# A change to a kernel

A Trainium2 kernel in raw Bass. Each change is traced through the code before it is run; then its result is given, and at the end why.

## The inputs

From the reference program:

~~~python
kernel_name = 'mk_cond_seq_d4_seqx_r8_1be322'
~~~

The reference program's inputs, by name, type and shape:

~~~text
x: float32 [32, 32, 128]
itok_B_0_2: int32 [32]
itok_B_0_15: int32 [32]
condB_gatescore: float32 [32]
condB_safetyscore: float32 [32]
L0_cond_w1_nr: float32 [128, 128]
L0_cond_b1_nr: float32 [128]
L0_cond_w2_nr: float32 [128, 128]
L0_cond_b2_nr: float32 [128]
L0_cond_w1_tsr: float32 [128, 128]
L0_cond_b1_tsr: float32 [128]
L0_cond_w2_tsr: float32 [128, 128]
L0_cond_b2_tsr: float32 [128]
L0_cond_w1_sr: float32 [128, 256]
L0_cond_b1_sr: float32 [256]
L0_cond_w2_sr: float32 [256, 128]
L0_cond_b2_sr: float32 [128]
L0_cond_w3_sr: float32 [128, 128]
L0_cond_b3_sr: float32 [128]
L0_cond_gamma: float32 [128]
L0_cond_beta: float32 [128]
L1_cond_down_W: float32 [32, 128]
L1_cond_down_b: float32 [32]
L1_cond_up_W: float32 [128, 32]
L1_cond_up_b: float32 [128]
L1_cond_expert_W: float32 [16, 32, 32]
L1_cond_expert_b: float32 [16, 32]
L1_cond_domain_emb: float32 [16, 32]
L1_cond_ln_gamma: float32 [128]
L1_cond_ln_beta: float32 [128]
L2_cond_Wq: float32 [128, 128]
L2_cond_bq: float32 [128]
L2_cond_Wk: float32 [128, 128]
L2_cond_bk: float32 [128]
L2_cond_Wv: float32 [128, 128]
L2_cond_bv: float32 [128]
L2_cond_Wo: float32 [128, 128]
L2_cond_bo: float32 [128]
L2_cond_W1: float32 [128, 512]
L2_cond_b1: float32 [512]
L2_cond_W2: float32 [512, 128]
L2_cond_b2: float32 [128]
L2_cond_gamma1: float32 [128]
L2_cond_beta1: float32 [128]
L2_cond_gamma2: float32 [128]
L2_cond_beta2: float32 [128]
L3_cond_U: float32 [128, 32]
L3_cond_V: float32 [128, 32]
L3_cond_safety_bias: float32 [128]
L3_cond_gate_w1: float32 [32, 128]
L3_cond_gate_b1: float32 [32]
L3_cond_gate_w2: float32 [1, 32]
L3_cond_gate_b2: float32 [1]
L3_cond_resp_w: float32 [128, 32]
L3_cond_resp_b: float32 [128]
~~~

## The kernel

This version passes the check below. Parts that the changes do not touch are left out, as marked.

~~~python
from contextlib import ExitStack
import numpy as np
import concourse.bass as bass
from concourse import mybir
F32 = mybir.dt.float32
BF16 = mybir.dt.bfloat16
F16 = mybir.dt.float16
I32 = mybir.dt.int32
ALU = mybir.AluOpType
ACT = mybir.ActivationFunctionType
AX = mybir.AxisListType
P = 128
S = 32
B = 32
NH = 16
DH = P // NH
A = 32
E = 16
EX = E + 2
R = 32
Q = 4
NT = 2
HT = B * S // NT
HB = B // NT
FF = 4
# ... lines 26 to 31 stand in the diff
COLS = ["b1_nr", "b1_tsr", "b1_sr0", "b1_sr1", "b2_sr", "gamma0", "beta0", "down_b",
        "gamma2a", "beta2a", "bq", "bk", "bv", "gamma2", "beta2", "f0", "f1", "f2", "f3",
# ... lines 34 to 36 left out
COL = {n: i for i, n in enumerate(COLS)}
ROWS = ["gamma0", "beta0", "up_b", "gamma1", "beta1", "bo", "b2", "resp_b", "safety_bias"]
ROW = {n: i for i, n in enumerate(ROWS)}
def build(nc, src, out_dram):
    with ExitStack() as ctx:
        def sb(name, cols, dt=F32, rows=P):
            return ctx.enter_context(nc.sbuf_tensor(name, [rows, cols], dt))
        def sem(name):
            return ctx.enter_context(nc.semaphore(name))
        def view(t, off, dims, p0=0, rows=P):
            a = t[p0:p0 + rows, off:off + 1]
            return bass.AP(a.tensor, a.offset, [list(a.ap[0])] + [list(d) for d in dims])
        xF = sb("xF", NT * HT)
        xT = sb("xT", NT * HT)
        w0 = sb("w0", 9 * P)
        col = sb("col", len(COLS))
        rows = sb("rows", len(ROWS) * P)
# ... lines 54 to 67 stand in the diff
        respw = exp_pack[:, A * A + 3 * P:A * A + 4 * P]
        identb = bf_pack[:, 0:P]
        maskl = bf_pack[:, P:2 * P]
        maskr = bf_pack[:, 2 * P:2 * P + S]
# ... lines 72 to 74 left out
        headmask = col[:, COL["head0"]:COL["head0"] + Q]
        keymask = col[:, COL["quad0"]:COL["quad0"] + Q]
        cidx = col[0:3, COL["branch"]:COL["branch"] + 1]
        ids = sb("ids", B, rows=EX)
# ... lines 79 to 83 left out
        half_pos = sb("half_pos", 1, rows=2 * R)
# ... lines 85 to 99 left out
        a0T = [sb(f"a0T{t}", HT) for t in range(NT)]
        tmp = [sb(f"tmp{t}", HT) for t in range(NT)]
        hid = [sb(f"hid{t}", P) for t in range(NT)]
        hid2 = [sb(f"hid2{t}", P) for t in range(NT)]
# ... lines 104 to 115 stand in the diff
        exT = [sb(f"exT{t}", Q * HT) for t in range(NT)]
# ... lines 117 to 130 left out
        smod = sb("smod", 8)
# ... lines 132 to 150 stand in the diff
        m3 = sb("m3", P)
        filler = sb("filler", HT, BF16)
        S_ = [ctx.enter_context(nc.psum_tensor(f"S{i}", [P, 512], F32)) for i in range(4)]
        B0 = ctx.enter_context(nc.psum_tensor("B0", [P, 512], F32))
# ... lines 155 to 161 stand in the diff
            "onehot_ready", "chosen_ready", "expert_picked", "expbd_ready",
            "zeroed", "halves_ready", "rowsums_ready", "vones_ready", "ids_step",
            "pre_ready", "h_ready", "pre_z", "z_ready", "y0_ready",
# ... lines 165 to 188 stand in the diff
        def _(sp):
            def load(dst, what, key):
                sp.dma_start(dst, src[what]).then_inc(ld[key], 16)
            load(w0[:, 0:4 * P], "w0a", "w0")
            load(xF[:, 0:HT], "xFa", "x0")
            load(col[:], "col", "col")
            load(id_pack[:], "ids", "ids")
# ... lines 196 to 201 stand in the diff
            load(w1[:], "w1", "w1")
            load(rows[:], "rows", "rows")
# ... lines 204 to 212 left out
        def _(pe):
            mm = nc.tensor.matmul
# ... lines 215 to 217 left out
            def keep_warm(bank, k, *free):
# ... lines 219 to 235 stand in the diff
                for o8 in range(A // Q):
                    mm(B2[:, B * o8:B * o8 + B], expw[:, o8 * P:(o8 + 1) * P], onehot[:],
                       start=True, stop=True)
                for k in range(2):
                    i = mm(B2[:, 256:256 + B], expbe[:, k * P:(k + 1) * P], onehot[:],
                           start=(k == 0), stop=(k == 1))
                i.then_inc(s["expert_picked"], 1)
# ... lines 243 to 257 left out
            def L0_second(t, *free):
# ... lines 259 to 262 left out
                mm(B0[:], view(offb, 2, [(0, P)], rows=3),
                   view(other, t * HB, [(1, HB), (0, S)], rows=3), start=True, stop=False,
                   skip_group_check=True)
                pe.wait_ge(s["h_ready"], 4 * t + 2)
                for k in range(2):
# ... lines 268 to 280 stand in the diff
                       start=(c == 0), stop=False, skip_group_check=True)
                    mm(o, hnr[t][:, tok], w0[:, 4 * P:5 * P], start=False, stop=False,
                       skip_group_check=True)
                    mm(o, htsr[t][:, tok], w0[:, 5 * P:6 * P], start=False, stop=False,
                       skip_group_check=True)
            def L0_third_sr(t):
                pe.wait_ge(s["z_ready"], t + 1)
                for c in range(Q):
                    tok = slice(c * P, (c + 1) * P)
                    i = mm(B1[:, tok], zsr[t][:, tok], w0[:, 8 * P:9 * P], start=False, stop=True,
                           skip_group_check=True)
                i.then_inc(s["y0_ready"], 1)
            def to_F(what, t, *free):
                source, done, signal = {"a": (n, ln[0]["n"], "aF_pre"),
                                        "h": (n, ln[2]["n"], "hF_pre"),
                                        "c": (cT, s["ctx_ready"], "cF_pre"),
# ... lines 297 to 303 stand in the diff
                                            source[t][:, c * P:(c + 1) * P], ident[:])
                i.then_inc(s[signal], 1)
            def L1_down(t, *free):
                after(free)
                if t == 0:
                    pe.wait_ge(ld["w1"], 16)
                pe.wait_ge(s["aF_ready"], t + 1)
                for c in range(Q):
                    i = mm(S_[0][c * A:(c + 1) * A, 0:P], w1[:, 0:A], aF[t][:, c * P:(c + 1) * P],
                           start=True, stop=True)
                i.then_inc(s["hid_pre"], 1)
            def L1_expert(t, *free):
# ... lines 316 to 319 left out
                for j in range(Q):
                    sl = slice(j * S, (j + 1) * S)
# ... lines 322 to 324 left out
                i.then_inc(s["hid2_pre"], 1)
# ... lines 326 to 332 stand in the diff
                pe.wait_ge(ld["w2"], 16)
                pe.wait_ge(s["hF_ready"], t + 1)
                mm(B0[:], w2[:, 0:P], hF[t][:], start=True, stop=True).then_inc(s["q_pre"], 1)
            def keys(t, *free):
                after(free)
                pe.wait_ge(ld["w2"], 16)
                pe.wait_ge(s["hF_ready"], t + 1)
                mm(B1[:], w2[:, P:2 * P], hF[t][:], start=True, stop=True).then_inc(s["k_pre"], 1)
            def values(t, *free):
                after(free)
                pe.wait_ge(ld["w2"], 16)
# ... lines 344 to 371 stand in the diff
                   start=False, stop=True, skip_group_check=True).then_inc(s["s_sub"], 1)
            def context(t, r, *free):
                after(free)
                pe.wait_ge(s["v_ready"], t + 1)
# ... lines 376 to 393 left out
            def ff_in(t, k, *free):
                after(free)
                pe.wait_ge(ld["w3"], 16)
                pe.wait_ge(s["fF_ready"], t + 1)
                mm(S_[k][:], w3[:, k * P:(k + 1) * P], fF[t][:], start=True, stop=True)\
                    .then_inc(s["ff_pre"], 1)
# ... lines 400 to 426 left out
            def response(t, *free):
                after(free)
                pe.wait_ge(s["oF_ready"], t + 1)
                pe.wait_ge(s["gs_mc"], 4)
                for c in range(Q):
                    sl = slice(c * P, (c + 1) * P)
                    i = mm(B0[:, sl], oF[t][:, sl], m3[:], start=True, stop=True)
# ... lines 434 to 440 stand in the diff
                                    (G[:, 0:P], basisR, respw), (G[:, 0:P], basisT, t2))[k]
                mm(out, left[:], right[:], start=True, stop=True).then_inc(s["gs_m"], 1)
# ... lines 443 to 566 stand in the diff
            ff_out(1, 3)
# ... lines 568 to 577 left out
        @block.scalar
# ... lines 579 to 589 stand in the diff
                    .then_inc(s["zeroed"], 1)
            def modulation():
                act.wait_ge(ld["col"], 16)
# ... lines 593 to 609 left out
            def evac_a(t):
                evac_n("aF_pre", "aF_ready", t, aF[t][:], "gamma0", "beta0")
            def evac_h(t):
                evac_n("hF_pre", "hF_ready", t, hF[t][:], "gamma2a", "beta2a")
# ... lines 614 to 619 left out
            def evac_o(t):
                act.wait_ge(s["oF_pre"], t + 1)
                nc.scalar.copy(oF[t][:], B2[:]).then_inc(s["oF_ready"], 1)
# ... lines 623 to 626 left out
            def evac_q(t):
                act.wait_ge(s["q_pre"], t + 1)
                nc.scalar.activation(q32[t][:], B0[:], ACT.Identity, bias=c_("bq"))\
                    .then_inc(s["q_ready"], 1)
            def evac_k(t):
# ... lines 632 to 649 stand in the diff
                nc.scalar.activation(ex[t][:, r * HT:(r + 1) * HT], S_[r][:], ACT.Exp,
                                     scale=float(DH) ** -0.5).then_inc(s["ex_ready"], 1)
# ... lines 652 to 655 left out
            def gate_relu(t):
                act.wait_ge(s["h1_pre"], t + 1)
                nc.scalar.activation(view(h1[t], 0, [(S, HB), (1, S)], rows=R),
                                     view(G, 0, [(1, HB), (0, S)], rows=R), ACT.Relu,
                                     bias=c_("gate_b1", 0, R),
                                     scale=1.0 / S).then_inc(s["h1_ready"], 1)
            def gate_tanh(t):
                act.wait_ge(s["gate_pre"], t + 1)
                if t == 0:
                    act.wait_ge(s["gb_ready"], 1)
# ... lines 666 to 749 stand in the diff
            evac_o(1)
            gate_relu(1)
            gate_tanh(1)
# ... lines 753 to 771 stand in the diff
                v = ve[:, t * Q:(t + 1) * Q]
                nc.gpsimd.tensor_scalar(v, view(mv, t * Q * 2 + 1, [(2, Q)]), EPS, None, ALU.add)\
                    .then_inc(ln[i]["ve"], 1)
                pool.wait_ge(ln[i]["ve"], t + 1)
                nc.gpsimd.tensor_tensor(rstd[:, t * Q:(t + 1) * Q], v, half_neg[:, 0:Q], ALU.pow)\
                    .then_inc(ln[i]["rstd"], 1)
# ... lines 778 to 806 left out
            def row_sums():
# ... lines 808 to 814 left out
                nc.gpsimd.tensor_tensor(rsb[:], rows[:, ROW["resp_b"] * P:(ROW["resp_b"] + 1) * P],
# ... lines 816 to 897 stand in the diff
                for c in range(Q):
                    v.bn_stats(st[:, (t * Q + c) * 6:(t * Q + c + 1) * 6],
                               source[:, c * P:(c + 1) * P]).then_inc(ln[i]["stats"], 1)
# ... lines 901 to 957 left out
            def hidden2(t):
                dve.wait_ge(s["hid2_pre"], t + 1)
                dve.wait_ge(s["expbd_ready"], 5)
                v.tensor_tensor(view(hid2[t], 0, [(S, Q), (1, S)]),
                                view(S_[1], 0, [(S, Q), (1, S)]),
                                view(expb, t * Q, [(1, Q), (0, S)]), ALU.add)\
                    .then_inc(s["hid2_ready"], 1)
# ... lines 965 to 971 stand in the diff
                    dve.wait_ge(ld["rows"], 16)
                v.tensor_tensor(q4(tmp[t]), q4(n[t]), bc(rows, ROW["gamma1"]), ALU.mult)\
                    .then_inc(s["a1_tmp"], 1)
                dve.wait_ge(s["a1_tmp"], t + 1)
                v.tensor_tensor(q4(a1T[t]), q4(tmp[t]), bc(rows, ROW["beta1"]), ALU.add)\
                    .then_inc(s["a1_ready"], 1)
# ... lines 978 to 992 stand in the diff
                dve.wait_ge(s["s_ready"], 4 * t + r + 1)
                v.tensor_reduce(mx[t][:, r * HB:(r + 1) * HB], view(S_[r], 0, [(S, HB), (1, S)]),
                                AX.X, ALU.max, negate=True).then_inc(s["mx_ready"], 1)
            def turn(t, r):
                sl = slice(r * HT, (r + 1) * HT)
# ... lines 998 to 1011 left out
            def sum_x1(t):
                dve.wait_ge(s["wo_ready"], t + 1)
                dve.wait_ge(s["a1bo_ready"], t + 1)
                v.tensor_tensor(x1[t][:], B0[:], a1bo[t][:], ALU.add).then_inc(s["x1_ready"], 1)
# ... lines 1016 to 1027 left out
            def evac_pool(t):
                dve.wait_ge(s["pool_pre"], t + 1)
                v.tensor_copy(pool_s[t][:], G[:, 0:HB]).then_inc(s["pooled"], 1)
# ... lines 1031 to 1039 left out
            def final(t):
                dve.wait_ge(s["r_ready"], t + 1)
                dve.wait_ge(s["stren_ready"], t + 1)
                for c in range(Q):
                    sl = slice(c * P, (c + 1) * P)
                    k = t * Q + c
# ... lines 1046 to 1187 stand in the diff
            final(0)
# ... lines 1189 to 1193 left out
def layout(i):
# ... lines 1195 to 1213 left out
        return np.repeat(a.reshape(8, Q), S, axis=1).T
# ... lines 1215 to 1232 left out
    rows = {"gamma0": "L0_gamma", "beta0": "L0_beta", "up_b": "L1_up_b", "gamma1": "L1_ln_gamma",
            "beta1": "L1_ln_beta", "bo": "L2_bo", "b2": "L2_b2", "resp_b": "L3_resp_b",
            "safety_bias": "L3_safety_bias"}
    out["rows"] = c(np.broadcast_to(np.concatenate([f[rows[k]] for k in ROWS]), (P, len(ROWS) * P)))
    eye = np.eye(A, dtype=np.float32).reshape(1, A * A)
    none = np.zeros((2, A), np.float32)
    emb = f["L1_domain_emb"]
    expert = np.zeros((R, A * A + 4 * P), np.float32)
    expert[:EX, :A * A] = np.concatenate([f["L1_expert_W"].reshape(E, A * A), eye, eye], 0)
    expert[:EX, A * A:A * A + P] = np.tile(np.concatenate([f["L1_expert_b"], none], 0), Q)
    expert[:EX, A * A + P:A * A + 2 * P] = np.tile(np.concatenate([emb, emb[-1:], emb[:1]], 0), Q)
    expert[:3, A * A + 2 * P:A * A + 3 * P] = [f["L0_b2_nr"], f["L0_b2_tsr"], f["L0_b3_sr"]]
    expert[:, A * A + 3 * P:] = f["L3_resp_w"].T
# ... lines 1246 to 1258 stand in the diff
    bf[:, 2 * P:2 * P + S] = np.where(np.arange(S)[None] > p[:, None] % S, MASKED, 0.0)
# ... lines 1260 to 1274 left out
~~~

## The check

Each version is built for the chip and then run in the instruction-level simulator with its race detector on. The run must end, and the outputs must be finite and agree with the reference within bounds. A version can fail by a data race, a semaphore race, a deadlock, NaN or inf, wrong values, a read of memory that it has not written, or a refusal by the build. The simulator fills memory that was never written with NaN and refuses most reads of bytes that still belong to an earlier tile.

## Change 1, to the kernel above

~~~diff
--- before.py
+++ after.py
@@ -26,6 +26,7 @@
 HD = A + Q
 EPS = 1e-5
 GS_EPS = 1e-8
+GS_SKIP = 1e30
 OFF = -1e9
 MASKED = -1e30
 L0_ORDER = (2, 3, 0, 1)
@@ -54,14 +55,15 @@
         w1 = sb("w1", A + Q * P + A)
         w2 = sb("w2", 4 * P)
         w3 = sb("w3", 2 * FF * P)
-        gs_pack = sb("gs_pack", 2 * P + 2 * R)
+        gs_pack = sb("gs_pack", 4 * R + P)
+        ident = sb("ident", P)
         exp_pack = sb("exp_pack", A * A + 4 * P, rows=R)
         bf_pack = sb("bf_pack", 2 * P + S + 3, BF16)
         id_pack = sb("id_pack", 2 * B, I32, rows=EX)
-        ident = gs_pack[:, 0:P]
-        uv = gs_pack[0:2 * R, P:2 * P]
-        gsneg = gs_pack[0:2 * R, 2 * P:2 * P + R]
-        gsdiag = gs_pack[0:2 * R, 2 * P + R:2 * P + 2 * R]
+        gs_cols = gs_pack[:, 0:2 * R]
+        gs_eps = gs_pack[0:2 * R, 2 * R:3 * R]
+        gs_eye = gs_pack[0:2 * R, 3 * R:4 * R]
+        uvT = gs_pack[0:2 * R, 4 * R:4 * R + P]
         expw = exp_pack[0:EX, 0:A * A]
         expbe = exp_pack[0:EX, A * A:A * A + 2 * P]
         b2c = exp_pack[0:3, A * A + 2 * P:A * A + 3 * P]
@@ -104,12 +106,7 @@
         a1T = [sb(f"a1T{t}", HT) for t in range(NT)]
         hF = [sb(f"hF{t}", HT) for t in range(NT)]
         q32, k32 = hnr, htsr
-        qh = [sb(f"qh{t}", HT, F16) for t in range(NT)]
-        ql = [sb(f"ql{t}", HT, F16) for t in range(NT)]
-        kh = [sb(f"kh{t}", HT, F16) for t in range(NT)]
-        kl = [sb(f"kl{t}", HT, F16) for t in range(NT)]
-        qbh = [sb(f"qbh{t}", Q * HT, F16) for t in range(NT)]
-        qbl = [sb(f"qbl{t}", Q * HT, F16) for t in range(NT)]
+        qb = [sb(f"qb{t}", Q * HT) for t in range(NT)]
         vbd = [sb(f"vbd{t}", HB * Q * HD) for t in range(NT)]
         mx = [sb(f"mx{t}", Q * HB, BF16) for t in range(NT)]
         ex = [sb(f"ex{t}", Q * HT) for t in range(NT)]
@@ -132,19 +129,21 @@
         smod4 = sb("smod4", 8)
         stren = sb("stren", 8)
         res = y
-        gsq = sb("gsq", P, rows=2 * R)
-        gsjunk = sb("gsjunk", P, rows=2 * R)
-        gsn2 = sb("gsn2", R, rows=2 * R)
-        gsn = sb("gsn", R, rows=2 * R)
-        gsne = sb("gsne", R, rows=2 * R)
+        gsw = sb("gsw", 2 * R, rows=2 * R)
+        gsb = [sb(f"gsb{k}", R + 1, rows=2 * R) for k in range(2)]
+        gss = sb("gss", R, rows=2 * R)
+        gsu = sb("gsu", R, rows=2 * R)
         gsr = sb("gsr", R, rows=2 * R)
-        gsr2 = sb("gsr2", R, rows=2 * R)
-        minus_two = sb("minus_two", 1, rows=2 * R)
         gsc = sb("gsc", R, rows=2 * R)
         gsf = sb("gsf", R, rows=2 * R)
-        gsd = sb("gsd", R + 1, rows=2 * R)
-        uo = sb("uo", P, rows=R)
-        vo = sb("vo", P, rows=R)
+        gse = sb("gse", R, rows=2 * R)
+        gsjunk = sb("gsjunk", R, rows=2 * R)
+        gsn = sb("gsn", 4, rows=2 * R)
+        gst = sb("gst", R, rows=2 * R)
+        gstT = sb("gstT", R, rows=2 * R)
+        uov = sb("uov", 2 * P, rows=R)
+        uo = uov[:, 0:P]
+        vo = uov[:, P:2 * P]
         basisT = sb("basisT", P)
         basisR = sb("basisR", P, rows=R)
         t2 = sb("t2", P)
@@ -155,7 +154,7 @@
         B1 = ctx.enter_context(nc.psum_tensor("B1", [P, 512], F32))
         B2 = ctx.enter_context(nc.psum_tensor("B2", [P, 512], F32))
         G = ctx.enter_context(nc.psum_tensor("G", [P, 512], F32))
-        ld = {k: sem("ld_" + k) for k in ("ids", "col", "bf", "w0", "x0", "w0b", "gs", "expert",
+        ld = {k: sem("ld_" + k) for k in ("ids", "col", "bf", "w0", "x0", "w0b", "gs", "ident", "expert",
                                           "x1", "xT", "w1", "rows", "w2", "w3")}
         s = {k: sem(k) for k in (
             "filler_ready",
@@ -165,24 +164,26 @@
             "y0_sum", "y1_sum", "x1_ready", "a0_tmp", "a0T_ready",
             "aF_pre", "aF_ready", "hF_pre", "hF_ready", "fF_pre", "fF_ready",
             "hid_pre", "hid_ready", "hid2_pre", "hid2_ready", "up_ready", "a1_tmp", "a1_ready",
-            "q_pre", "k_pre", "q_ready", "k_ready", "qh_ready", "kh_ready", "ql_ready", "q_split", "k_split",
+            "q_pre", "k_pre", "q_ready", "k_ready", "q_split",
             "v_pre", "v_ready", "s_ready", "mx_ready", "s_sub", "ex_ready", "exT_ready",
             "pv_ready", "rden_ready", "ctx_ready", "cF_pre", "cF_ready", "wo_ready",
             "a1bo_ready", "xd_tmp", "xd_ready",
             "ff_pre", "g_ready", "ff_ready", "u_ready", "o_ready", "oF_pre", "oF_ready",
             "pool_pre", "pooled", "h1_pre", "h1_ready", "gate_pre", "gate_act", "mod_ready", "stren_step",
             "stren_ready", "resp_ready", "r_ready", "res_ready", "stored", "gb_ready",
-            "gs_q", "gs_sq", "gs_n", "gs_ne", "gs_c", "gs_rec", "gs_f", "gs_col",
-            "gs_d", "gs_uv", "gs_m", "gs_mc",
+            "gs_gram", "gs_w", "gs_row", "gs_root", "gs_den", "gs_rec", "gs_fac", "gs_two", "gs_sym",
+            "gs_tri", "gs_res", "gs_norm", "gs_nroot", "gs_nden", "gs_nrec", "gs_scaled", "gs_turned",
+            "gs_q", "gs_uv", "gs_m", "gs_mc",
         )}
         ln = [{k: sem(f"ln{i}_{k}") for k in ("stats", "mv", "ve", "rstd", "n")}
               for i in range(4)]
         ln_source = [y, y, a1T, x1]
         def stepper(one):
             state = [0]
-            def gs():
-                one(state[0])
-                state[0] += 1
+            def gs(n):
+                for _ in range(n):
+                    one(state[0])
+                    state[0] += 1
             return gs
         block = ctx.enter_context(nc.Block())
         @block.sync
@@ -196,6 +197,7 @@
             load(bf_pack[:], "bf", "bf")
             load(w0[:, 4 * P:9 * P], "w0b", "w0b")
             load(gs_pack[:], "gs", "gs")
+            load(ident[:], "ident", "ident")
             load(exp_pack[:], "expert", "expert")
             load(xF[:, HT:2 * HT], "xFb", "x1")
             load(xT[:], "xT", "xT")
@@ -219,17 +221,19 @@
                 after(free)
                 for _ in range(k):
                     mm(bank[:], filler[:, 0:P], filler[:], start=True, stop=True)
-            def gs_step(i):
-                if i == 0:
-                    pe.wait_ge(ld["gs"], 16)
-                else:
-                    pe.wait_ge(s["gs_col"], i)
+            def gs_gram():
+                pe.wait_ge(ld["gs"], 16)
                 for k in range(2):
                     half = slice(k * R, (k + 1) * R)
-                    j = mm(G[half, 0:P], view(ident, k * R + i, [(0, R)], k * R, R), uv[half, :],
+                    j = mm(G[half, 0:R], gs_cols[:, half], gs_cols[:, half], start=True, stop=True)
+                j.then_inc(s["gs_gram"], 1)
+            def gs_basis():
+                pe.wait_ge(s["gs_turned"], 1)
+                for k in range(2):
+                    half = slice(k * R, (k + 1) * R)
+                    j = mm(G[0:R, k * P:(k + 1) * P], gstT[half, :], uvT[half, :],
                            start=True, stop=True)
                 j.then_inc(s["gs_q"], 1)
-            gs = stepper(gs_step)
             def pick_experts():
                 pe.wait_ge(ld["expert"], 16)
                 pe.wait_ge(s["onehot_ready"], 1)
@@ -268,13 +272,13 @@
                     i = mm(B0[:], w0[:, (6 + k) * P:(7 + k) * P], hsr[t][:, k * HT:(k + 1) * HT],
                            start=False, stop=(k == 1), skip_group_check=True)
                 i.then_inc(s["pre_z"], 1)
-            def L0_third(t, *free):
+            def L0_third(t, c0, c1, *free):
                 after(free)
                 pe.wait_ge(ld["w0b"], 16)
                 pe.wait_ge(ld["expert"], 16)
                 pe.wait_ge(s["chosen_ready"], 2)
                 pe.wait_ge(s["h_ready"], 4 * t + 4)
-                for c in range(Q):
+                for c in range(c0, c1):
                     tok = slice(c * P, (c + 1) * P)
                     o = B1[:, tok]
                     mm(o, chosen[:, (t * Q + c) * P:(t * Q + c + 1) * P], b2c[:],
@@ -297,7 +301,7 @@
                                         "f": (n, ln[3]["n"], "fF_pre"),
                                         "o": (oT, s["o_ready"], "oF_pre")}[what]
                 after(free)
-                pe.wait_ge(ld["gs"], 16)
+                pe.wait_ge(ld["ident"], 16)
                 pe.wait_ge(done, t + 1)
                 for c in range(Q):
                     i = nc.tensor.transpose(B2[:, c * P:(c + 1) * P],
@@ -326,7 +330,7 @@
             def L1_up(t, *free):
                 after(free)
                 pe.wait_ge(s["hid2_ready"], t + 1)
-                mm(B1[:], hid2[t][:], w1[:, A:A + Q * P], start=True, stop=True)\
+                mm(G[:], hid2[t][:], w1[:, A:A + Q * P], start=True, stop=True)\
                     .then_inc(s["up_ready"], 1)
             def queries(t, *free):
                 after(free)
@@ -344,28 +348,27 @@
                 pe.wait_ge(s["hF_ready"], t + 1)
                 for b in range(HB):
                     for h in range(Q):
-                        i = mm(S_[3][h * S:(h + 1) * S, b * A:(b + 1) * A],
+                        i = mm(G[h * S:(h + 1) * S, b * A:(b + 1) * A],
                                hF[t][:, b * S:(b + 1) * S],
                                view(w2, 2 * P + h * DH, [(A, Q), (1, DH)]), start=True, stop=True)
                 i.then_inc(s["v_pre"], 1)
-            def scores(t, r, *free):
+            def scores(t, *free):
                 after(free)
                 pe.wait_ge(ld["bf"], 16)
-                rows_ = slice(r * A, (r + 1) * A)
-                mm(S_[r][:], maskl[rows_, :], view(maskr, 0, [(0, HB), (1, S)], r * A, A),
-                   start=True, stop=False, skip_group_check=True)
+                for r in range(Q):
+                    rows_ = slice(r * A, (r + 1) * A)
+                    mm(S_[r][:], maskl[rows_, :], view(maskr, 0, [(0, HB), (1, S)], r * A, A),
+                       start=True, stop=False, skip_group_check=True)
                 pe.wait_ge(s["q_split"], t + 1)
-                pe.wait_ge(s["k_split"], t + 1)
+                pe.wait_ge(s["k_ready"], t + 1)
                 for b in range(HB):
-                    qs = qbh[t][rows_, b * P:(b + 1) * P]
-                    qsl = qbl[t][rows_, b * P:(b + 1) * P]
                     sl = slice(b * S, (b + 1) * S)
-                    o = S_[r][:, sl]
-                    mm(o, qs, kh[t][rows_, sl], start=False, stop=False, skip_group_check=True)
-                    mm(o, qs, kl[t][rows_, sl], start=False, stop=False, skip_group_check=True)
-                    i = mm(o, qsl, kh[t][rows_, sl], start=False, stop=(b == HB - 1),
-                           skip_group_check=True)
-                i.then_inc(s["s_ready"], 1)
+                    for r in range(Q):
+                        rows_ = slice(r * A, (r + 1) * A)
+                        i = mm(S_[r][:, sl], qb[t][rows_, b * P:(b + 1) * P], k32[t][rows_, sl],
+                               start=False, stop=(b == HB - 1), skip_group_check=True)
+                        if b == HB - 1:
+                            i.then_inc(s["s_ready"], 1)
             def subtract(t, r):
                 pe.wait_ge(s["mx_ready"], 4 * t + r + 1)
                 mm(S_[r][:], identb[:], view(mx[t], r * HB, [(1, HB), (0, S)]),
@@ -434,7 +437,7 @@
                 i.then_inc(s["resp_ready"], 1)
             def gs_matrix(k):
                 if k == 0:
-                    pe.wait_ge(s["gs_uv"], 2)
+                    pe.wait_ge(s["gs_uv"], 1)
                 else:
                     pe.wait_ge(s["gs_mc"], k)
                 out, left, right = ((G[:, 0:P], vo, uo), (G[0:R, 0:P], uo[:, 0:R], vo),
@@ -443,124 +446,84 @@
             pe.wait_ge(s["filler_ready"], 1)
             keep_warm(S_[0], 8)
             L0_first(0, 0)
-            gs()
+            gs_gram()
             L0_first(0, 1)
             L0_first(0, 2)
             L0_first(0, 3)
-            gs()
             L0_second(0)
-            L0_third(0)
-            gs()
+            pick_experts()
+            L0_third(0, 0, Q)
             L0_third_sr(0)
             L0_first(1, 0, ("h_ready", 1))
             L0_first(1, 1, ("h_ready", 2))
-            gs()
             L0_first(1, 2, ("h_ready", 3))
-            pick_experts()
-            gs()
             L0_first(1, 3, ("h_ready", 4))
+            to_F("a", 0, ("expbd_ready", 5))
             L0_second(1, ("z_ready", 1))
-            gs()
-            L0_third(1, ("y0_sum", 1))
-            gs()
-            to_F("a", 0, ("expbd_ready", 5))
+            L1_down(0, ("h_ready", 5))
+            L0_third(1, 0, 1, ("y0_sum", 1))
+            L1_expert(0, ("h_ready", 6))
+            L0_third(1, 1, 3)
+            L1_up(0, ("gs_w", 2))
+            L0_third(1, 3, Q)
             L0_third_sr(1)
-            L1_down(0, ("h_ready", 5))
-            gs()
-            L1_expert(0, ("h_ready", 6))
-            keep_warm(B0, 1, ("z_ready", 2))
-            L1_up(0, ("y0_sum", 2))
-            gs()
-            keep_warm(B0, 9, ("z_ready", 2))
-            gs()
+            keep_warm(S_[3], 8, ("h_ready", 8))
             to_F("a", 1, ("aF_ready", 1))
-            keep_warm(S_[3], 6, ("h_ready", 8))
-            gs()
             L1_down(1, ("hid_ready", 1))
             L1_expert(1, ("hid2_ready", 1))
             L1_up(1, ("y1_sum", 1))
-            gs()
-            keep_warm(S_[2], 5, ("h_ready", 7))
             to_F("h", 0, ("aF_ready", 2))
-            gs()
             queries(0, ("z_ready", 2))
-            keys(0, ("y1_sum", 2))
-            gs()
-            values(0, ("h_ready", 8))
-            gs()
-            scores(0, 0, ("hid_ready", 2))
-            keep_warm(S_[2], 5, ("h_ready", 7))
-            gs()
-            scores(0, 1, ("hid2_ready", 2))
-            scores(0, 2, ("h_ready", 7))
-            gs()
+            keys(0, ("y0_sum", 2))
+            values(0, ("y1_sum", 2))
+            keep_warm(S_[3], 3, ("h_ready", 8))
+            scores(0, ("hid_ready", 2), ("hid2_ready", 2), ("h_ready", 8))
+            to_F("h", 1, ("hF_ready", 1))
+            queries(1, ("q_ready", 1))
+            keys(1, ("k_ready", 1))
             subtract(0, 0)
-            scores(0, 3, ("v_ready", 1))
-            to_F("h", 1, ("hF_ready", 1))
-            gs()
             subtract(0, 1)
             subtract(0, 2)
             subtract(0, 3)
-            queries(1, ("q_ready", 1))
-            gs()
-            keys(1, ("k_ready", 1))
-            values(1, ("ex_ready", 4))
-            gs()
+            values(1, ("v_ready", 1))
             context(0, 0, ("q_ready", 2), ("k_ready", 2))
-            scores(1, 0, ("ex_ready", 1))
-            keep_warm(B2, 1, ("hF_ready", 2))
-            gs()
             context(0, 1)
+            scores(1, ("ex_ready", 4))
             context(0, 2)
             context(0, 3)
-            gs()
-            scores(1, 1, ("ex_ready", 2))
             to_F("c", 0, ("hF_ready", 2))
-            gs()
-            scores(1, 2, ("ex_ready", 3))
             subtract(1, 0)
             subtract(1, 1)
-            gs()
+            subtract(1, 2)
+            subtract(1, 3)
             wo(0, ("ctx_ready", 1))
-            scores(1, 3, ("v_ready", 2))
-            gs()
+            keep_warm(B2, 2, ("cF_ready", 1))
             context(1, 0, ("x1_ready", 1), ("ctx_ready", 1))
             context(1, 1)
-            subtract(1, 2)
-            subtract(1, 3)
-            keep_warm(B2, 6, ("cF_ready", 1))
             context(1, 2)
-            gs()
             context(1, 3)
             keep_warm(B2, 3, ("cF_ready", 1))
             to_F("f", 0, ("cF_ready", 1))
-            gs()
-            keep_warm(S_[0], 2, ("ex_ready", 5))
             ff_in(0, 0, ("ex_ready", 5))
             to_F("c", 1, ("fF_ready", 1))
             ff_in(0, 1, ("ex_ready", 6))
-            gs()
             wo(1, ("ctx_ready", 2))
             ff_in(0, 2, ("ex_ready", 7))
             ff_in(0, 3, ("ex_ready", 8))
-            gs()
             ff_out(0, 0, ("ctx_ready", 2))
             ff_out(0, 1)
             ff_out(0, 2)
             ff_out(0, 3)
-            gs()
-            keep_warm(B2, 8, ("cF_ready", 2))
             to_F("f", 1, ("cF_ready", 2))
-            gs()
             ff_in(1, 0, ("g_ready", 1))
             ff_in(1, 1, ("g_ready", 2))
-            gs()
+            to_F("o", 0, ("fF_ready", 2))
+            ff_in(1, 2, ("g_ready", 3))
+            ff_in(1, 3, ("g_ready", 4))
+            gs_basis()
             ff_out(1, 0, ("u_ready", 1))
-            ff_in(1, 2, ("g_ready", 3))
-            to_F("o", 0, ("fF_ready", 2))
+            gs_matrix(0)
             ff_out(1, 1)
-            gs_matrix(0)
-            ff_in(1, 3, ("g_ready", 4))
             gs_matrix(1)
             ff_out(1, 2)
             gs_matrix(2)
@@ -579,11 +542,6 @@
         def _(act):
             def c_(name, r0=0, r1=P):
                 return col[r0:r1, COL[name]:COL[name] + 1]
-            def gs_step(i):
-                act.wait_ge(s["gs_q"], i + 1)
-                nc.scalar.activation(gsq[:], G[0:2 * R, 0:P], ACT.Square,
-                                     accum_out=gsn2[:, i:i + 1]).then_inc(s["gs_sq"], 1)
-            gs = stepper(gs_step)
             act.wait_ge(s["filler_ready"], 1)
             for dst, cols in ((expbd, NT * Q * P), (vbd[0], HB * Q * HD), (vbd[1], HB * Q * HD)):
                 nc.scalar.copy(dst[:], view(filler, 0, [(0, cols // P), (1, P)]))\
@@ -632,18 +590,12 @@
                 act.wait_ge(s["k_pre"], t + 1)
                 nc.scalar.activation(k32[t][:], B1[:], ACT.Identity, bias=c_("bk"))\
                     .then_inc(s["k_ready"], 1)
-            def half_q(t):
-                act.wait_ge(s["q_ready"], t + 1)
-                nc.scalar.copy(qh[t][:], q32[t][:]).then_inc(s["qh_ready"], 1)
-            def half_k(t):
-                act.wait_ge(s["k_ready"], t + 1)
-                nc.scalar.copy(kh[t][:], k32[t][:]).then_inc(s["kh_ready"], 1)
             def evac_v(t):
                 act.wait_ge(s["vones_ready"], t + 1)
                 act.wait_ge(s["v_pre"], t + 1)
                 for h in range(Q):
                     i = nc.scalar.copy(view(vbd[t], h * DH, [(HD, HB * Q), (1, DH)], h * S, S),
-                                       view(S_[3], 0, [(DH, HB * Q), (1, DH)], h * S, S))
+                                       view(G, 0, [(DH, HB * Q), (1, DH)], h * S, S))
                 i.then_inc(s["v_ready"], 1)
             def exps(t, r):
                 act.wait_ge(s["s_sub"], 4 * t + r + 1)
@@ -666,84 +618,48 @@
                 nc.scalar.activation(sact[:, t * Q:(t + 1) * Q], G[:, 0:Q], ACT.Tanh,
                                      bias=gb2h[:], scale=0.5).then_inc(s["gate_act"], 1)
             modulation()
-            gs()
             L0_gelu(0, 0)
             L0_gelu(0, 1)
             L0_gelu(0, 2)
-            gs()
             L0_gelu(0, 3)
             L0_second_gelu(0)
-            gs()
             L0_gelu(1, 0)
-            gs()
             L0_gelu(1, 1)
             L0_gelu(1, 2)
-            gs()
             L0_gelu(1, 3)
-            gs()
+            evac_a(0)
             L0_second_gelu(1)
-            gs()
-            evac_a(0)
             hid_gelu(0)
-            gs()
-            gs()
-            gs()
             evac_a(1)
-            gs()
             hid_gelu(1)
-            gs()
             evac_h(0)
-            gs()
             evac_q(0)
-            half_q(0)
-            gs()
             evac_k(0)
-            half_k(0)
             evac_v(0)
-            gs()
-            gs()
-            gs()
+            evac_h(1)
             exps(0, 0)
-            gs()
-            evac_h(1)
             exps(0, 1)
             exps(0, 2)
             exps(0, 3)
-            gs()
             evac_q(1)
-            half_q(1)
             evac_k(1)
-            half_k(1)
-            gs()
             evac_v(1)
-            gs()
-            gs()
             evac_c(0)
-            gs()
             exps(1, 0)
-            gs()
             exps(1, 1)
-            gs()
             exps(1, 2)
             exps(1, 3)
-            gs()
             evac_f(0)
-            gs()
             evac_c(1)
-            gs()
             ff_gelu(0, 0)
             ff_gelu(0, 1)
-            gs()
             ff_gelu(0, 2)
             ff_gelu(0, 3)
-            gs()
             evac_f(1)
-            gs()
             ff_gelu(1, 0)
             ff_gelu(1, 1)
-            gs()
+            evac_o(0)
             ff_gelu(1, 2)
-            evac_o(0)
             ff_gelu(1, 3)
             gate_relu(0)
             gate_tanh(0)
@@ -753,19 +669,13 @@
         @block.gpsimd
         def _(pool):
             def gs_step(i):
-                pool.wait_ge(s["gs_sq"], i + 1)
-                nc.gpsimd.tensor_tensor(gsn[:, i:i + 1], gsn2[:, i:i + 1], half_pos[:], ALU.pow)\
-                    .then_inc(s["gs_n"], 1)
-                pool.wait_ge(s["gs_n"], i + 1)
-                nc.gpsimd.tensor_scalar(gsne[:, i:i + 1], gsn[:, i:i + 1], GS_EPS, None, ALU.add)\
-                    .then_inc(s["gs_ne"], 1)
-                pool.wait_ge(s["gs_ne"], i + 1)
-                nc.gpsimd.tensor_tensor(gsr2[:, i:i + 1], gsne[:, i:i + 1], minus_two[:], ALU.pow)\
-                    .then_inc(s["gs_rec"], 1)
-                pool.wait_ge(s["gs_rec"], i + 1)
-                pool.wait_ge(s["gs_c"], i + 1)
-                nc.gpsimd.tensor_tensor(gsf[:, i:i + 1], gsc[:, i:i + 1], gsr2[:, i:i + 1],
-                                        ALU.mult).then_inc(s["gs_f"], 1)
+                pool.wait_ge(s["gs_row"], i + 1)
+                nc.gpsimd.tensor_tensor(gss[:, i:i + 1], gsb[i % 2][:, 0:1], half_pos[:], ALU.pow)\
+                    .then_inc(s["gs_root"], 1)
+            def gs_last_root():
+                pool.wait_ge(s["gs_norm"], 1)
+                nc.gpsimd.tensor_tensor(gsn[:, 1:2], gsn[:, 0:1], half_pos[:], ALU.pow)\
+                    .then_inc(s["gs_nroot"], 1)
             gs = stepper(gs_step)
             def rstd_of(i, t):
                 pool.wait_ge(ln[i]["mv"], t + 1)
@@ -816,82 +726,80 @@
                                         rows[:, ROW["safety_bias"] * P:
                                              (ROW["safety_bias"] + 1) * P],
                                         ALU.add).then_inc(s["rowsums_ready"], 1)
-            def split_k(t):
-                pool.wait_ge(s["kh_ready"], t + 1)
-                nc.gpsimd.tensor_tensor(kl[t][:], k32[t][:], kh[t][:], ALU.subtract)\
-                    .then_inc(s["k_split"], 1)
             nc.gpsimd.memset(half_neg[:], -0.5).then_inc(s["halves_ready"], 1)
             nc.gpsimd.memset(half_pos[:], 0.5).then_inc(s["halves_ready"], 1)
-            nc.gpsimd.memset(minus_two[:], -2.0).then_inc(s["halves_ready"], 1)
-            pool.wait_ge(s["halves_ready"], 3)
+            pool.wait_ge(s["halves_ready"], 2)
+            gs(3)
             value_ones(0)
+            gs(1)
             value_ones(1)
-            gs()
-            gs()
             row_sums()
-            gs()
-            gs()
             rstd_of(0, 0)
-            gs()
+            gs(2)
             a0(0)
-            gs()
-            gs()
-            gs()
+            gs(1)
+            rstd_of(1, 0)
+            gs(2)
             rstd_of(0, 1)
-            gs()
-            rstd_of(1, 0)
-            gs()
+            rstd_of(2, 0)
+            gs(1)
             a0(1)
-            gs()
-            rstd_of(2, 0)
-            gs()
             a1_bo(0)
-            gs()
             rstd_of(1, 1)
-            gs()
-            split_k(0)
-            gs()
+            gs(2)
+            rstd_of(2, 1)
             a1_bo(1)
-            gs()
-            rstd_of(2, 1)
-            gs()
-            gs()
-            gs()
-            split_k(1)
-            gs()
-            gs()
-            gs()
-            gs()
-            gs()
+            gs(7)
             skip_sum(0)
-            gs()
+            gs(1)
             rstd_of(3, 0)
-            gs()
-            gs()
-            gs()
+            gs(4)
             skip_sum(1)
-            gs()
             rstd_of(3, 1)
-            gs()
-            gs()
-            gs()
+            gs(7)
+            gs_last_root()
         @block.vector
         def _(dve):
             v = nc.vector
-            def gs_dot_step(i):
-                dve.wait_ge(s["gs_sq"], i + 1)
-                if i == 0:
-                    dve.wait_ge(ld["gs"], 16)
-                else:
-                    dve.wait_ge(s["gs_col"], i)
-                v.tensor_tensor_reduce(gsjunk[:], uv[:], G[0:2 * R, 0:P], gsneg[:, i:i + 1], 0.0,
-                                       ALU.mult, ALU.add, gsc[:, i:i + 1]).then_inc(s["gs_c"], 1)
-            def gs_update_step(i):
-                dve.wait_ge(s["gs_f"], i + 1)
-                v.scalar_tensor_tensor(uv[:], G[0:2 * R, 0:P], gsf[:, i:i + 1], uv[:],
-                                       ALU.mult, ALU.add).then_inc(s["gs_col"], 1)
-            gs_dot = stepper(gs_dot_step)
-            gs_update = stepper(gs_update_step)
+            def gs_start():
+                dve.wait_ge(ld["gs"], 16)
+                v.tensor_copy(gsw[:, R:2 * R], gs_eye[:]).then_inc(s["gs_w"], 1)
+                dve.wait_ge(s["gs_gram"], 1)
+                v.tensor_copy(gsw[:, 0:R], G[0:2 * R, 0:R]).then_inc(s["gs_w"], 1)
+                dve.wait_ge(s["gs_w"], 2)
+                gs_row(0)
+            def gs_row(i):
+                v.stream_shuffle(gsb[i % 2][:], gsw[:, i:i + R + 1], [i] * R)\
+                    .then_inc(s["gs_row"], 1)
+            def gs_step(i):
+                one = slice(i, i + 1)
+                row = gsb[i % 2]
+                dve.wait_ge(s["gs_root"], i + 1)
+                v.tensor_tensor(gsu[:, one], gss[:, one], gs_eps[:, one], ALU.add)\
+                    .then_inc(s["gs_den"], 1)
+                dve.wait_ge(s["gs_den"], i + 1)
+                v.reciprocal(gsr[:, one], gsu[:, one]).then_inc(s["gs_rec"], 1)
+                dve.wait_ge(s["gs_rec"], i + 1)
+                v.scalar_tensor_tensor(gsf[:, one], row[:, 0:1], gsr[:, one], gsr[:, one],
+                                       ALU.mult, ALU.mult).then_inc(s["gs_two"], 1)
+                v.scalar_tensor_tensor(gsc[:, one], gsw[:, one], gsr[:, one], gsr[:, one],
+                                       ALU.mult, ALU.mult).then_inc(s["gs_fac"], 1)
+                dve.wait_ge(s["gs_two"], i + 1)
+                dve.wait_ge(s["gs_fac"], i + 1)
+                v.scalar_tensor_tensor(gse[:, one], gsf[:, one], 2.0, gsc[:, one],
+                                       ALU.subtract, ALU.mult).then_inc(s["gs_sym"], 1)
+                v.scalar_tensor_tensor(gsw[:, R:R + 1 + i], row[:, R - i:R + 1], gsc[:, one],
+                                       gsw[:, R:R + 1 + i], ALU.mult, ALU.subtract,
+                                       reverse1=True).then_inc(s["gs_tri"], 1)
+                dve.wait_ge(s["gs_sym"], i + 1)
+                v.scalar_tensor_tensor(gsw[:, i + 1:R], row[:, 1:R - i], gse[:, one],
+                                       gsw[:, i + 1:R], ALU.mult, ALU.add)\
+                    .then_inc(s["gs_res"], 1)
+                dve.wait_ge(s["gs_res"], i + 1)
+                dve.wait_ge(s["gs_tri"], i + 1)
+                if i < R - 2:
+                    gs_row(i + 1)
+            gs = stepper(gs_step)
             def stats(i, t):
                 source = ln_source[i][t]
                 dve.wait_ge(s[("y0_sum", "y1_sum", "a1_ready", "x1_ready")[i]], t + 1)
@@ -965,7 +873,7 @@
             def sum1(t):
                 dve.wait_ge(s["up_ready"], t + 1)
                 dve.wait_ge(s["a0T_ready"], t + 1)
-                v.tensor_tensor(y[t][:], B1[:], a0T[t][:], ALU.add).then_inc(s["y1_sum"], 1)
+                v.tensor_tensor(y[t][:], G[:], a0T[t][:], ALU.add).then_inc(s["y1_sum"], 1)
             def affine1(t):
                 dve.wait_ge(ln[1]["n"], t + 1)
                 if t == 0:
@@ -978,15 +886,9 @@
             def qs_(t_):
                 return view(t_, 0, [(S, HB), (1, S)])
             def split_q(t):
-                dve.wait_ge(s["qh_ready"], t + 1)
-                v.tensor_tensor(ql[t][:], q32[t][:], qh[t][:], ALU.subtract)\
-                    .then_inc(s["ql_ready"], 1)
+                dve.wait_ge(s["q_ready"], t + 1)
                 for h in range(Q):
-                    v.tensor_scalar(view(qbh[t], h * S, [(P, HB), (1, S)]), qs_(qh[t]),
-                                    headmask[:, h:h + 1], None, ALU.mult)
-                dve.wait_ge(s["ql_ready"], t + 1)
-                for h in range(Q):
-                    i = v.tensor_scalar(view(qbl[t], h * S, [(P, HB), (1, S)]), qs_(ql[t]),
+                    i = v.tensor_scalar(view(qb[t], h * S, [(P, HB), (1, S)]), qs_(q32[t]),
                                         headmask[:, h:h + 1], None, ALU.mult)
                 i.then_inc(s["q_split"], 1)
             def maxima(t, r):
@@ -1046,142 +948,106 @@
                     v.scalar_tensor_tensor(res[t][:, sl], tmp[t][:, sl], stren[:, k:k + 1],
                                            oT[t][:, sl], ALU.mult, ALU.add)\
                         .then_inc(s["res_ready"], 1)
+            def gs_norms():
+                v.tensor_tensor_reduce(gsjunk[:], gsw[:, 0:R], gs_eye[:], 1.0, 0.0, ALU.mult,
+                                       ALU.add, gsn[:, 0:1]).then_inc(s["gs_norm"], 1)
             def gs_finish():
-                v.reciprocal(gsr[:], gsne[:]).then_inc(s["gs_d"], 1)
-                dve.wait_ge(s["gs_d"], 1)
-                v.tensor_tensor_reduce(gsjunk[:, 0:R], gsr[:], gsdiag[:], 1.0, 0.0, ALU.mult,
-                                       ALU.add, gsd[:, 0:1]).then_inc(s["gs_d"], 1)
-                dve.wait_ge(s["gs_d"], 2)
-                dve.wait_ge(s["gs_col"], R)
-                for k, dst in enumerate((uo, vo)):
-                    v.tensor_scalar(dst[:], uv[k * R:(k + 1) * R, :], gsd[k * R:(k + 1) * R, 0:1],
-                                    None, ALU.mult).then_inc(s["gs_uv"], 1)
+                dve.wait_ge(s["gs_nroot"], 1)
+                v.tensor_scalar(gsn[:, 2:3], gsn[:, 1:2], GS_EPS, None, ALU.add)\
+                    .then_inc(s["gs_nden"], 1)
+                dve.wait_ge(s["gs_nden"], 1)
+                v.reciprocal(gsn[:, 3:4], gsn[:, 2:3]).then_inc(s["gs_nrec"], 1)
+                dve.wait_ge(s["gs_nrec"], 1)
+                v.tensor_scalar(gst[:], gsw[:, R:2 * R], gsn[:, 3:4], None, ALU.mult)\
+                    .then_inc(s["gs_scaled"], 1)
+                dve.wait_ge(s["gs_scaled"], 1)
+                v.transpose(gstT[:], gst[:]).then_inc(s["gs_turned"], 1)
+            def gs_vectors():
+                dve.wait_ge(s["gs_q"], 1)
+                v.tensor_copy(uov[:], G[0:R, 0:2 * P]).then_inc(s["gs_uv"], 1)
             def gs_evac(k):
                 dst, n_ = ((basisT, P), (basisR, R), (t2, P), (m3, P))[k]
                 dve.wait_ge(s["gs_m"], k + 1)
                 v.tensor_copy(dst[:], G[0:n_, 0:P]).then_inc(s["gs_mc"], 1)
             setup_ids()
             modulation()
-            gs_dot()
-            gs_update()
-            gs_dot()
-            gs_update()
-            gs_dot()
+            gs_start()
+            gs(3)
+            place_experts()
+            gs(1)
             sum0(0)
-            gs_update()
             stats(0, 0)
-            gs_dot()
-            gs_update()
+            gs(1)
             apply(0, 0)
-            gs_dot()
-            gs_update()
-            place_experts()
-            gs_dot()
-            gs_update()
-            gs_dot()
+            gs(2)
+            hidden2(0)
+            sum1(0)
+            stats(1, 0)
+            gs(1)
+            apply(1, 0)
+            affine1(0)
+            stats(2, 0)
             sum0(1)
-            gs_update()
             stats(0, 1)
-            hidden2(0)
-            gs_dot()
-            gs_update()
-            sum1(0)
-            gs_dot()
-            stats(1, 0)
-            gs_update()
+            gs(1)
+            apply(2, 0)
             apply(0, 1)
-            gs_dot()
-            apply(1, 0)
-            gs_update()
-            affine1(0)
-            gs_dot()
-            stats(2, 0)
+            gs(1)
             hidden2(1)
-            gs_update()
             sum1(1)
-            gs_dot()
-            apply(2, 0)
-            gs_update()
             stats(1, 1)
-            gs_dot()
-            gs_update()
             split_q(0)
-            gs_dot()
-            gs_update()
-            gs_dot()
             apply(1, 1)
             affine1(1)
-            gs_update()
+            gs(1)
             stats(2, 1)
-            gs_dot()
+            gs(1)
             maxima(0, 0)
-            gs_update()
             maxima(0, 1)
+            maxima(0, 2)
+            maxima(0, 3)
             apply(2, 1)
-            gs_dot()
-            maxima(0, 2)
-            gs_update()
-            maxima(0, 3)
-            gs_dot()
+            gs(1)
             turn(0, 0)
             turn(0, 1)
-            gs_update()
             turn(0, 2)
-            gs_dot()
             turn(0, 3)
-            gs_update()
+            gs(1)
             split_q(1)
-            gs_dot()
-            gs_update()
-            gs_dot()
+            gs(3)
+            softmax_end(0)
             maxima(1, 0)
-            gs_update()
-            softmax_end(0)
-            gs_dot()
-            gs_update()
-            gs_dot()
             maxima(1, 1)
-            gs_update()
+            maxima(1, 2)
+            maxima(1, 3)
+            gs(2)
+            sum_x1(0)
+            stats(3, 0)
+            gs(1)
+            apply(3, 0)
             turn(1, 0)
-            gs_dot()
-            maxima(1, 2)
-            sum_x1(0)
-            gs_update()
             turn(1, 1)
-            maxima(1, 3)
-            gs_dot()
-            stats(3, 0)
             turn(1, 2)
             turn(1, 3)
-            gs_update()
-            gs_dot()
-            apply(3, 0)
-            gs_update()
+            gs(2)
             softmax_end(1)
-            gs_dot()
-            gs_update()
-            gs_dot()
+            gs(2)
             sum_x1(1)
-            gs_update()
             stats(3, 1)
-            gs_dot()
-            gs_update()
+            gs(1)
+            apply(3, 1)
+            gs(6)
+            gs_norms()
             gated_sum(0)
-            gs_dot()
-            apply(3, 1)
-            gs_update()
-            gs_dot()
             gated(0)
-            gs_update()
-            gs_dot()
-            gs_update()
             gs_finish()
+            gs_vectors()
             gs_evac(0)
             gs_evac(1)
             gs_evac(2)
             gs_evac(3)
+            evac_pool(0)
             gated_sum(1)
-            evac_pool(0)
             gated(1)
             response_bias(0)
             strength(0)
@@ -1246,13 +1112,14 @@
     out["expert"] = expert
     ids = np.concatenate([f["itok_B_0_15"], f["itok_B_0_2"]])
     out["ids"] = c(np.broadcast_to(ids, (EX, 2 * B)))
-    gs = np.zeros((P, 2 * P + 2 * R), np.float32)
+    gs = np.zeros((P, 4 * R + P), np.float32)
     p64 = np.arange(2 * R)[:, None] % R
-    gs[:, :P] = np.eye(P)
-    gs[:2 * R, P:2 * P] = np.concatenate([f["L3_U"].T, f["L3_V"].T], 0)
-    gs[:2 * R, 2 * P:2 * P + R] = -(p64 > np.arange(R)[None]).astype(np.float32)
-    gs[:2 * R, 2 * P + R:] = p64 == np.arange(R)[None]
+    gs[:, :R], gs[:, R:2 * R] = f["L3_U"], f["L3_V"]
+    gs[:2 * R, 2 * R:3 * R] = np.where(p64 > np.arange(R)[None], GS_EPS, GS_SKIP)
+    gs[:2 * R, 3 * R:4 * R] = p64 == np.arange(R)[None]
+    gs[:2 * R, 4 * R:] = np.concatenate([f["L3_U"].T, f["L3_V"].T], 0)
     out["gs"] = gs
+    out["ident"] = np.eye(P, dtype=np.float32)
     bf = np.zeros((P, 2 * P + S + 3), np.float32)
     bf[:, :P] = np.eye(P)
     bf[:, P:2 * P] = p[:, None] % S == p[None] % S
~~~

### Trace

1. The hunks, in order.
- Constants: `GS_SKIP = 1e30`.
- Packs: `gs_pack` becomes 4R+P = 256 columns (`gs_cols`, `gs_eps`, `gs_eye`, `uvT`), and `ident` gets its own buffer.
- Buffers: the fp16 q/k halves give way to fp32 `qb`. New `gsw`, `gsb[2]`, `gss`, `gsu`, `gse`, `gst`, `gstT`, `uov`.
- Semaphores and loads: `ld["ident"]`, new `gs_*` names, `stepper` takes a count.
- PE: `gs_gram`, `gs_basis`, split `L0_third`, `to_F` waits on `ident`, `L1_up` and `values` move to bank G, `scores` handles all four r, new order.
- ACT: gs, `half_q` and `half_k` removed; `evac_v` reads G; reorder.
- Pool: a root per step, `split_k` and `minus_two` removed, `halves_ready` 2.
- DVE: new recurrence, `split_q`, `sum1` from G, `gs_norms`, `gs_finish`, `gs_vectors`, reorder.
- Host: new `gs` layout and `ident`.

2. Space. The removed q/k tiles take 8 x 1024 + 4 x 4096 = 24576 bytes per partition; `qb` takes 2 x 8192 = 16384. The new gs tiles are small, so usage falls.

3. Step counts. DVE running totals: 3, 4, 5, 7, 8, 9, 10, 11, 12, 13, 14, 17, 19, 20, 22, 24, 25, 31. Pool: 3, 4, 6, 7, 9, 10, 12, 19, 20, 24, 31. Both end at 31, so i = 0..30. `gs_row(0)` plus `if i < R - 2: gs_row(i + 1)` gives rows 0..30, also 31. Counts agree.

4. Shapes. `gs_row(i)` copies `gsw[:, i:i+33]`: 0..32 at i=0, 15..47 at i=15, 30..62 at i=30, inside 64 columns. `row[:, R-i:R+1]` and `gsw[:, R:R+1+i]` have i+1 columns each: 1, 16, 31. `row[:, 1:R-i]` and `gsw[:, i+1:R]` have 31-i: 31, 16, 1. Row element R-i is source column R, so the transform columns line up.

5. Is the recurrence right? With c_j = G_ji r² and f = G_ii r², removing the projection gives G_jk + (f-2) c_j G_ik, which is `gse = (gsf - 2)*gsc` followed by mult and add. The transform takes `gsw - row*gsc`, by `ALU.subtract` with `reverse1=True`. For p ≤ i, `gs_eps` is 1e30, r is about 1e-30, and multiplying by r twice underflows to 0, so those rows stay put and nothing overflows. Column i is not written after step i-1, so the diagonal seen by `gs_norms` holds each residual's squared norm, as the old final scaling needs. Values close.

6. Is a read ahead of its write on DVE? The Trainium skill (VectorE) warns that the DRAIN does not make a same-engine read-after-write safe. Each link has a wait: `gs_root`, `gs_den`, `gs_rec`, `gs_two` and `gs_fac`, `gs_sym`, then `gs_res` and `gs_tri` before `gs_row(i + 1)`. `gs_start` waits `gs_w` 2 before row 0. Step 30 still waits `gs_res` and `gs_tri` at 31, so `gs_norms` is covered. `gsb[i % 2]` is rewritten only after the previous step's readers were awaited, Pool's among them by `gs_root`. No race.

7. End of the chain. `gs_norms` increments `gs_norm`; Pool writes `gsn[:, 1:2]`; `gs_finish` waits `gs_nroot`, `gs_nden`, `gs_nrec`, `gs_scaled`. The VectorE transpose works in independent 32x32 blocks, so on [64, 32] each half becomes its own transpose. `gs_basis` then forms sum_k T[j,k] u_k, which is the old `uo` and `vo`. `gs_vectors` copies [32, 256] and raises `gs_uv` to 1, the value `gs_matrix(0)` waits for.

8. `gs_basis` banks. For k=0, operands lie on partitions 0..31; for k=1, on 32..63. Both write `G[0:R, ...]`, so one bank and quadrant 0, at different columns. Can that collide? The Trainium skill (PSUM) says two TensorE writes from different row tiles of one tiling mode into one bank × quadrant raise a collision on silicon, and nothing separates the two matmuls. The removed `gs_step` wrote `G[half, ...]`, different quadrants. This is a real hazard on the chip. Whether the simulator's race detector models two matmuls of one queue overlapping is not shown by the printed lines. Values are unaffected if they run in order, since each has `start=True` on its own columns and nothing accumulates later. It stays open as the main risk.

9. Bank G reuse. `gs_gram` writes; DVE copies out and sets `gs_w` 2; `L1_up(0, ("gs_w", 2))`; `sum1(0)` sets `y1_sum` 1; `L1_up(1, ("y1_sum", 1))`; `values(0, ("y1_sum", 2))`; `values(1, ("v_ready", 1))`. `gs_basis` needs `v_ready` 2, which PE already awaited in `context(1, ...)` through `pe.wait_ge(s["v_ready"], t + 1)`. `gs_matrix(0)` waits for the copy. The pooling matmul's own guard is left out.

10. Score banks. `scores(0)` waits `hid_ready` 2 for S0, `hid2_ready` 2 for S1, `h_ready` 8 for S2 and S3. `scores(1)` waits `ex_ready` 4, after all four exps. The interleaved r tiles write separate banks `S_[r]`. `s_ready` rises once per r on the last b, in order, since matmuls complete in program order by the Trainium skill (TensorE). So `maxima` sees 4t+r+1 correctly.

11. B1 and B2. `keys(0, ("y0_sum", 2))` suffices because `sum1` no longer reads B1. `pick_experts` fills B2 before `to_F("a", 0, ("expbd_ready", 5))`. Split `L0_third` covers c = 0, 1..2, 3, with `start` only at c=0, and `L0_third_sr(1)` follows them all. The work between uses S1 and G.

12. Loads. `uvT` is read by PE after `gs_gram` waited `ld["gs"]`; DVE waits it in `gs_start`. `ident` is awaited in each `to_F`. Other uses of `ident`, if any, are left out.

13. Deadlock, early. DVE `place_experts` needs `pick_experts`, placed after `L0_second(0)`. `sum0(0)` follows; step 4 needs root 5, which Pool issues after `rstd_of(0, 0)`, whose stats are earlier on DVE. Step 6 needs root 7 behind `a0(0)`, which needs `apply(0, 0)`, earlier. Step 7 needs root 8 behind `rstd_of(1, 0)`, after `stats(1, 0)`. ACT's `evac_a(0)` comes before `L0_second_gelu(1)`, matching PE. Closed.

14. Deadlock, late. Step 9's root follows `rstd_of(2, 0)`. Step 19 needs root 20 behind `skip_sum(0)`, after `sum_x1(0)`. Step 24 needs root 25 behind `rstd_of(3, 1)`, after `stats(3, 1)`. PE's `to_F("h", 1)` ahead of `subtract(0, 0)` needs `apply(2, 1)`, which follows `maxima(0, 3)` and waits on no subtraction; ACT runs `evac_h(1)` before `exps(0, 0)`. `to_F("o", 0)` needs `gated(0)`, which precedes `gs_finish`; `gs_basis` comes later. ACT's `evac_o(0)` before `ff_gelu(1, 2)` matches PE. No cycle appears. A left-out wait on `halves_ready` 3 would hang, but none is printed.

15. Weighing. Arithmetic, counts, waits and bank guards close. The riskiest access is `gs_basis`, two row tiles into one bank and quadrant: possible as a bank conflict (B), but ordered on one queue, with `gs_q` on the last matmul and `dve.wait_ge(s["gs_q"], 1)` closing the read. The forecast is a pass, with that bank conflict as the leading alternative.

Verdict before the run: it passes the check (chance of passing: 69 in 100).

### Result

The version failed with a data race.

~~~text
PsumBankConflict: PSUM bank conflict (core 0): PE WRITE(G) and the earlier PE WRITE(G) both use PSUM bank 7, partitions 0-31, and nothing orders them: the earlier instruction is PE instruction #577 and engine PE is only synchronized with PE instructions through #568. PSUM collision: two Tensor Engine matmuls from different row tiles (stationary operands at SBUF partitions 0 and 32, tiling mode 32x32) write the same PSUM bank quadrant (partitions 0-31 and 0-31) without ordering. The PE array runs different row tiles of one tiling mode concurrently; on trn2 this is NRT error 1004 (PSUM_COLLISION) at 4 or more fp32 columns per matmul and silently wrong sums at 1-2 columns.
Prior Instruction I-851 :  PE Matmult wait:S[gs_turned]>=1 out=[dt.float32@G_set:[[512, 32], [1, 128]]] in=[dt.float32@gs_pack_set+128:[[256, 32], [1, 128]], dt.float32@gstT_set:[[32, 32], [1, 32]]] start_tensor_calc=True stop_tensor_calc=True tile_size=(32, 32) tile_position=(0, 0) 
Current Instruction I-852 :  PE Matmult out=[dt.float32@G_set+128:[[512, 32], [1, 128]]] in=[dt.float32@gs_pack_set+8320:[[256, 32], [1, 128]], dt.float32@gstT_set+1024:[[32, 32], [1, 32]]] start_tensor_calc=True stop_tensor_calc=True tile_size=(32, 32) tile_position=(32, 0)  update:S[gs_q]++1
~~~

## Trying a fix

Step 8 found it: the `gs_basis` matmuls I-851 and I-852 read row tiles at partitions 0 and 32 and write bank 7, partitions 0-31. Queue order leaves PE synchronized only through #568, before #577. A repair can supply a completion wait between them; it needs no other bank.

~~~diff
--- before.py
+++ after.py
@@ -232,7 +232,8 @@
                 for k in range(2):
                     half = slice(k * R, (k + 1) * R)
-                    j = mm(G[0:R, k * P:(k + 1) * P], gstT[half, :], uvT[half, :],
-                           start=True, stop=True)
-                j.then_inc(s["gs_q"], 1)
+                    if k == 1:
+                        pe.wait_ge(s["gs_q"], 1)
+                    mm(G[0:R, k * P:(k + 1) * P], gstT[half, :], uvT[half, :],
+                       start=True, stop=True).then_inc(s["gs_q"], 1)
             def pick_experts():
                 pe.wait_ge(ld["expert"], 16)
@@ -964,5 +965,5 @@
                 v.transpose(gstT[:], gst[:]).then_inc(s["gs_turned"], 1)
             def gs_vectors():
-                dve.wait_ge(s["gs_q"], 1)
+                dve.wait_ge(s["gs_q"], 2)
                 v.tensor_copy(uov[:], G[0:R, 0:2 * P]).then_inc(s["gs_uv"], 1)
             def gs_evac(k):
~~~

The first matmul now raises `gs_q` to 1 on completion, and PE waits for it before issuing the second, which raises it to 2. `gs_vectors` waits for 2, so it reads both halves. The second increment comes after PE's wait, so it cannot race with it, and no cycle arises. In `scores` each row tile has its own bank. What remains is a fault further on, in the reordered tail around bank G, whose pooling lines are left out. Chance of passing: 86 in 100.

The patched version passed the check.

The run confirms that the awaited increment orders the two writes and that the rest of the reordered program passes the check; the patched version was not run on a chip. The patch cures the fault. A completion wait was one possible repair, not the only one: outputs in different banks or quadrants would also have kept the two row tiles apart. The patch gives up the overlap of the two matmuls: PE stands at the wait until the first completes. The rest of change 1 stays, and the printed lines show no other place to mend.

## Why change 1 failed

The rule that decides the case stands in the message and in the PSUM rule that step 8 cites: different row tiles may not write one bank × quadrant at the same time, and disjoint columns do not help. A shared queue is not an order between them either; it takes a completion wait or an explicit drain, or outputs in different quadrants or banks. Before the change, `G[half, 0:P]` in `gs_step` sent each row tile to its own quadrant.

A chip would be harmed too: at 128 fp32 columns per matmul, the message gives error 1004. This kernel on a chip: not run.

The trace in hindsight. Step 8 found the pair, the bank, the quadrant and the rule, then left them open, doubting that the checker models two matmuls on one queue. Its sentence "Values are unaffected if they run in order" is true as a conditional, but it needs the first matmul to finish before the second starts, which row tiles do not give: step 10 has matmuls complete in program order, and that does not keep two row tiles from running concurrently. The same premise of one queue underlies step 15, where `dve.wait_ge(s["gs_q"], 1)` is said to close the read. That wait orders the DVE copy after the matmuls, and does nothing between the matmuls themselves.

The printed code and the rule were enough to find the hazard. The new `gs_gram`, whose operands span all 128 partitions, writes `G[half, 0:R]`, while `gs_basis` puts two row tiles at `G[0:R, ...]` with no wait between. A hazard called real for the chip should have decided the forecast, since the check runs with a race detector and a version fails by a data race, the heading under which the result files this bank conflict. Step 8 also noted that nothing separates the two, so the writes were unordered whatever the timing, and step 15's "ordered on one queue" was false.

To carry over. When matmuls whose operands start at different SBUF partitions, and so run as different row tiles, are pointed at one PSUM bank, compare the output partitions: two row tiles of one tiling mode need different quadrants or banks, or a wait or an explicit drain between them, because disjoint columns and a shared queue do not order them.
